# A change to a kernel

A Trainium2 kernel in raw Bass. Each change is traced through the code before it is run; then its result is given, and at the end why.

## The inputs

From the reference program:

~~~python
kernel_name = 'mk_gps_d1_gnn_r8_35c801'
~~~

The reference program's inputs, by name, type and shape:

~~~text
x: float32 [6250, 256]
src: int32 [200000]
dst: int32 [200000]
edge_type_20: int32 [200000]
edge_weight1: float32 [200000, 1]
L0_gnn_weight: float32 [20, 256, 256]
L0_mix_Wqkv: float32 [768, 256]
L0_mix_bqkv: float32 [768]
L0_mix_Wproj: float32 [256, 256]
L0_mix_bproj: float32 [256]
L0_mix_temperature: float32 [1, 8, 1, 1]
L0_ffn_W1: float32 [256, 1024]
L0_ffn_b1: float32 [1024]
L0_ffn_Wg: float32 [1024, 8]
L0_ffn_bg: float32 [8]
L0_ffn_Wd: float32 [8, 1024, 256]
L0_ffn_bd: float32 [8, 256]
~~~

## The kernel

This version passes the check below. Parts that the changes do not touch are left out, as marked.

~~~python
from contextlib import ExitStack
import numpy as np
import concourse.bass as bass
from concourse import mybir
# ... lines 5 to 10 stand in the diff
N, C = 6250, 256
KC = C // P
TILES = (N + P - 1) // P
NPAD = TILES * P
LAST = N - (TILES - 1) * P
LN_EPS = 1e-5
E, RELS = 200000, 20
GE = 4
GROUP = GE * P
WIN = 64
GPT = 4
GROUPS = 2 * GPT * TILES
CHUNKS = (GROUPS + P - 1) // P
COLS = GROUPS * GE
FULL_G, REST_E = E // GROUP, E % GROUP
WINDOWS = (N + WIN - 1) // WIN
AGG = N + WIN
assert GROUPS * GROUP >= E and FULL_G // P == CHUNKS - 1
HEADS, D = 8, 32
DV = D + 1
SHIFTS = D // 2
PAIRS = HEADS * SHIFTS * D
PT = PAIRS // P
# ... lines 34 to 38 left out
HID, EXP = 1024, 8
HC = HID // P
def after(eng, sem, value):
    if isinstance(value, int) and value <= 0:
        return
    eng.wait_ge(sem, value)
class Chain:
    def __init__(self, eng, sem, per=0):
        self.eng, self.sem, self.per, self.n, self.base = eng, sem, per, 0, 0
    def start(self, done):
        self.base, self.n = done * self.per, 0
    def end(self):
        assert self.n == self.per, (self.n, self.per)
    def mark(self, ins):
        self.n += 1
        ins.then_inc(self.sem, 1)
        return self.n
    def wait(self, n=None):
        self.eng.wait_ge(self.sem, self.base + (self.n if n is None else n))
    def __call__(self, ins):
        self.mark(ins)
        self.wait()
def loop(eng, body, first=1, last=TILES):
    body(first)
# ... lines 63 to 68 stand in the diff
    def __enter__(self):
        self.ctx.__enter__()
        return self
    def __exit__(self, *a):
        return self.ctx.__exit__(*a)
    def sb(self, name, shape, dt=F32):
        return self.ctx.enter_context(self.nc.sbuf_tensor(name, shape, dt))
    def ps(self, name, shape):
        return self.ctx.enter_context(self.nc.psum_tensor(name, shape, F32))
    def sem(self, name):
        return self.ctx.enter_context(self.nc.semaphore(name))
    def sems(self, name, n):
# ... lines 81 to 93 stand in the diff
        span = s.sb("e_span", [P, CHUNKS])
        wide = s.sb("e_wide", [P, 1])
        turned = s.ps("e_turned", [P, 2, GE, P])
        rows = s.ps("e_rows", [1, CHUNKS, P])
        count = s.ps("e_count", [1, 1])
        padded, loaded, ident_ready = s.sem("padded"), s.sem("loaded"), s.sem("ident_ready")
        ready, rows_ready, turned_sem, emptied = s.sem("ready"), s.sem("rows_ready"), s.sem("turned"), s.sem("emptied")
        steps = s.sem("dve_steps")
        block = s.block()
        named = {"src": src, "rel": rel, "dst": dst}
        def load(eng, out, a):
            eng.dma_start(out[:, 0:CHUNKS - 1, :],
                          a[0:(CHUNKS - 1) * P * GROUP].rearrange("(c g e) -> g c e", g=P, e=GROUP)).then_inc(loaded, 16)
            tail(eng, out[:, CHUNKS - 1, :], a)
        def tail(eng, out, a):
            g0, g1 = (CHUNKS - 1) * P, FULL_G
            eng.dma_start(out[0:g1 - g0, :], a[g0 * GROUP:g1 * GROUP].rearrange("(g e) -> g e", e=GROUP)).then_inc(loaded, 16)
            eng.dma_start(out[g1 - g0:g1 - g0 + 1, 0:REST_E], a[g1 * GROUP:E].rearrange("(g e) -> g e", g=1)).then_inc(loaded, 16)
        @block.sync
        def _(sp):
            sp.wait_ge(padded, 5)
            for k in ("dst", "src", "rel"):
# ... lines 116 to 121 stand in the diff
                nc.gpsimd.memset(raw[k][:, CHUNKS - 1, :], 0).then_inc(padded, 1)
            nc.gpsimd.memset(raw["dst"][:, CHUNKS - 1, :], N - 1).then_inc(padded, 1)
            nc.gpsimd.memset(top[:], 0).then_inc(padded, 1)
            nc.gpsimd.memset(nrm[:, CHUNKS - 1, :], 0.0).then_inc(padded, 1)
            nc.gpsimd.memset(keep.ident[:], 0.0).then_inc(ident_ready, 1)
            pool.wait_ge(ident_ready, 1)
            nc.gpsimd.affine_select(out=keep.ident[:], in_=keep.ident[:], compare_op=ALU.not_equal, fill=1.0,
                                    base=0, pattern=[[-1, P]], channel_multiplier=1).then_inc(ident_ready, 1)
# ... lines 130 to 136 stand in the diff
            v.wait_ge(loaded, 16 * 14)
            step.mark(nc.vector.tensor_copy(dstf[:], raw["dst"][:]))
            step.mark(nc.vector.tensor_copy(topf[:], top[:]))
            step.mark(nc.vector.tensor_scalar(idx[:], raw["src"][:], float(RELS), None, ALU.mult))
            step.wait()
            step.mark(nc.vector.tensor_tensor(idx[:], idx[:], raw["rel"][:], ALU.add))
            step.mark(nc.vector.tensor_reduce(low[:], dstf[:], AX_X, ALU.min))
            step.mark(nc.vector.tensor_reduce(high[:, 0:CHUNKS - 1], dstf[:, 0:CHUNKS - 1, :], AX_X, ALU.max))
            step.mark(nc.vector.tensor_reduce(high[:, CHUNKS - 1:CHUNKS], topf[:], AX_X, ALU.max))
            step.wait()
            step.mark(nc.vector.tensor_tensor(span[:], high[:], low[:], ALU.subtract))
            for c in range(CHUNKS):
                step.mark(nc.vector.tensor_scalar(dstf[:, c, :], dstf[:, c, :], low[:, c:c + 1], None, ALU.subtract))
            step.wait()
            step(nc.vector.tensor_scalar(span[:], span[:], float(WIN), None, ALU.is_ge))
            nc.vector.tensor_reduce(wide[:], span[:], AX_X, ALU.add).then_inc(ready, 1)
            v.wait_ge(rows_ready, 1)
            nc.vector.tensor_copy(keep.base[:], rows[:].rearrange("o c g -> o (c g)")[:, 0:GROUPS]).then_inc(emptied, 1)
            nc.vector.tensor_copy(keep.far[:], count[:]).then_inc(emptied, 1)
            n = 0
            for out in (keep.winT, keep.idxT, keep.nrmT):
                for c in range(CHUNKS):
                    g = min(P, GROUPS - c * P)
                    v.wait_ge(turned_sem, n + 1)
                    nc.vector.tensor_copy(out[:, c * P * GE:(c * P + g) * GE].rearrange("p (g j) -> p j g", j=GE),
                                          turned[:, n % 2, :, 0:g]).then_inc(emptied, 1)
                    n += 1
# ... lines 164 to 170 stand in the diff
            n = 0
            for a in (dstf, idx, nrm):
                for c in range(CHUNKS):
                    after(pe, emptied, n + 1 if n >= 2 else 0)
                    for j in range(GE):
                        last = nc.tensor.transpose(turned[:, n % 2, j, :], a[:, c, j * P:(j + 1) * P], keep.ident[:])
                    last.then_inc(turned_sem, 1)
# ... lines 178 to 271 stand in the diff
            with eng.Fori(1, TILES // 2) as i:
# ... lines 273 to 329 stand in the diff
        self.nc, self.keep, self.table, self.first = nc, keep, table, first
        self.counted = counted
        k = f"g_{tag}"
        self.rows = s.sb(f"{k}_rows", [P, GPT, GE, C])
        self.where = s.sb(f"{k}_where", [P, GPT, GE], I32)
        self.hot = s.sb(f"{k}_hot", [P, GPT, GE, WIN])
        self.node_regs = [nc.vector.alloc_register(f"{k}_node{j}") for j in range(GPT)]
        self.sum = s.ps(f"{k}_sum", [P, 2, 512])
        self.where_ready, self.pool_go = s.sem("where_ready"), s.sem("pool_go")
        self.equal_ready = s.sem("equal_ready")
        self.gathered = s.sems("gathered", GPT)
        self.hot_ready = s.sem("hot_ready")
        self.summed = s.sem("summed")
        self.added = s.sem("added")
    def cols(self, at, j=0, n=GPT * GE):
        return bass.ds((at - 1) * (GPT * GE) + (self.first + j) * GE, n)
    def pool_fetch(self, pool, i, at=None):
        at = i if at is None else at
        for j in range(GPT):
# ... lines 349 to 354 left out
            for t in range(GE):
                self.nc.gpsimd.indirect_dma_start(
                    self.rows[:, j, t, :], None, self.table,
                    bass.IndirectOffsetOnAxis(ap=self.where[:, j, t:t + 1], axis=0)).then_inc(self.gathered[j], 16)
    def vector_hot(self, v, i, at=None):
# ... lines 360 to 368 left out
        self.nc.vector.tensor_tensor(hot, hot, cols(self.keep.nrmT), ALU.mult).then_inc(self.hot_ready, 1)
        v.load(self.node_regs, self.keep.base[0:1, bass.ds((at - 1) * GPT + self.first, GPT)])
    def tensor_sum(self, pe, i, j):
# ... lines 372 to 379 left out
        last.then_inc(self.summed, 1)
    def vector_add(self, v, i, j):
        v.wait_ge(self.summed, GPT * (i - 1) + (j + 1))
        after(v, self.added, GPT * (i - 1) + j)
        node = v.snap(self.node_regs[j], min_val=0, max_val=N)
        self.nc.vector.tensor_tensor(self.keep.aggT[:, :, bass.ds(node, WIN)], self.keep.aggT[:, :, bass.ds(node, WIN)],
                                     self.sum[:, j % 2, 0:KC * WIN].rearrange("p (k w) -> p k w", w=WIN),
                                     ALU.add).then_inc(self.added, 1)
def heads(a, n):
    return a.rearrange("p (h d) -> p h d", d=n)
HP = HEADS // 2
DV2 = 2 * DV
RES = 2 * D
def pair_features(nc, out, z, hp, ready):
    a = z[:, 2 * hp:2 * hp + 2, :]
    part = a.ap[0]
    shifted = bass.AP(a.tensor, a.offset, [part, (DW, 2), (1, SHIFTS), (1, D)])
    plain = bass.AP(a.tensor, a.offset, [part, (DW, 2), (0, SHIFTS), (1, D)])
    n = 2 * SHIFTS * D
    nc.vector.tensor_tensor(out[:, hp * n:(hp + 1) * n].rearrange("p (h s d) -> p h s d", s=SHIFTS, d=D),
                            plain, shifted, ALU.mult).then_inc(ready, 1)
def rest_features(nc, out, z, ready):
    nc.vector.tensor_tensor(out[:, :, 0:D], z[:, :, 0:D], z[:, :, SHIFTS:DW], ALU.mult).then_inc(ready, 1)
    nc.vector.tensor_copy(out[:, :, D:RES], z[:, :, 0:D]).then_inc(ready, 1)
def root_inverse(nc, step, inv, sd, ss):
    step(nc.vector.reciprocal(inv[:], sd[:]))
# ... lines 406 to 413 stand in the diff
        xT = s.sb("m_xT", [P, KC, P])
        kv = s.sb("m_kv", [P, 2 * C])
        sq = s.sb("m_sq", [P, C])
        ss, sd, inv = (s.sb(f"m_{n}", [P, HEADS]) for n in ("ss", "sd", "inv"))
        kd = s.sb("m_kd", [P, HEADS, DW])
        kk = s.sb("m_kk", [P, PAIRS])
        kr = s.sb("m_kr", [P, HEADS, RES + 1])
        v1 = s.sb("m_v1", [P, HEADS, DV])
        proj = s.ps("m_proj", [P, 512])
        acc = s.ps("m_acc", [P, HP + 1, 512])
        x_ready, projected, kv_ready, squared = s.sem("x_ready"), s.sem("projected"), s.sem("kv_ready"), s.sem("squared")
        ss_ready, sd_ready, feats_ready, v_ready, multiplied = (s.sem(n) for n in (
            "ss_ready", "sd_ready", "feats_ready", "v_ready", "multiplied"))
        pairsT = s.sb("m_pairsT", [P, HP, 512])
        restT = s.sb("m_restT", [P, HP, 2 * RES])
        oneT = s.sb("m_oneT", [P, HP])
        zeroed, steps, kd_ready, emptied, turned = (s.sem(n) for n in ("zeroed", "dve_steps", "kd_ready", "emptied", "turned"))
        block = s.block()
        @block.gpsimd
        def _(pool):
            nc.gpsimd.memset(v1[:], 1.0).then_inc(zeroed, 1)
            nc.gpsimd.memset(kr[:], 1.0).then_inc(zeroed, 1)
            for a in (pairsT, restT, oneT, keep.mom, keep.momw):
                nc.gpsimd.memset(a[:], 0.0).then_inc(zeroed, 1)
            loop(pool, lambda i: g.pool_fetch(pool, i))
        @block.scalar
        def _(act):
            def tile(t):
                act.wait_ge(kv_ready, t)
                nc.scalar.activation(sq[:], kv[:, 0:C], ACT.Square).then_inc(squared, 1)
                act.wait_ge(ss_ready, t)
                nc.scalar.activation(sd[:], ss[:], ACT.Sqrt).then_inc(sd_ready, 1)
# ... lines 446 to 452 left out
        def _(v):
            step = Chain(v, steps, 5)
            def fix(t):
                after(v, projected, t - 1)
                nc.vector.tensor_scalar(xT[:], keep.xnT[:, :, bass.ds((t - 1) * P, P)], 1.0, None,
                                        ALU.mult).then_inc(x_ready, 1)
            def norm(t):
# ... lines 460 to 462 left out
                nc.vector.tensor_tensor(kv[:], proj[:], keep.bias_qkv[:, C:3 * C], ALU.add).then_inc(kv_ready, 1)
                v.wait_ge(squared, t)
                step(nc.vector.tensor_reduce(ss[:], heads(sq[:], D), AX_X, ALU.add))
                nc.vector.tensor_scalar(ss[:], ss[:], ROOT_EPS * ROOT_EPS, None, ALU.max).then_inc(ss_ready, 1)
                v.wait_ge(sd_ready, t)
                root_inverse(nc, step, inv, sd, ss)
                scaled = inv[:].rearrange("p (h o) -> p h o", o=1)
                for a, n in ((0, D), (D, SHIFTS)):
                    last = nc.vector.scalar_tensor_tensor(out=kd[:, :, a:a + n], in0=heads(kv[:, 0:C], D)[:, :, 0:n],
# ... lines 472 to 479 left out
            nc.vector.memset(keep.aggT[:], 0.0).then_inc(zeroed, 1)
# ... lines 481 to 486 left out
            def body(i):
# ... lines 488 to 493 left out
                for hp in range(HP):
                    if not is_last(i):
                        v.wait_ge(multiplied, HP * (i - 1) + (hp + 1))
# ... lines 497 to 499 left out
            v.wait_ge(multiplied, HP * TILES)
            for h2 in range(2):
                rows = slice(64 * h2, 64 * h2 + DV)
                rest = acc[rows, HP, 0:HP * (RES + 1)].rearrange("p (a f) -> p a f", f=RES + 1)
                nc.vector.tensor_copy(pairsT[rows], acc[rows, 0:HP, :]).then_inc(emptied, 1)
                nc.vector.tensor_copy(restT[rows, :, h2 * RES:(h2 + 1) * RES], rest[:, :, 0:RES]).then_inc(emptied, 1)
                nc.vector.tensor_copy(oneT[rows, :], rest[:, :, RES]).then_inc(emptied, 1)
            v.wait_ge(turned, 1)
            for h2 in range(2):
                src = slice(64 * h2, 64 * h2 + DV)
                dst = slice(DV * h2, DV * h2 + DV)
# ... lines 511 to 520 left out
        def _(pe):
            def project(t):
                pe.wait_ge(x_ready, t)
# ... lines 524 to 527 left out
            def multiply(i, hp):
                first = isinstance(i, int) and i == 1
                m = LAST if is_last(i) else P
                pe.wait_ge(feats_ready, 3 * HP * (i - 1) + 3 * (hp + 1))
                pe.wait_ge(v_ready, HP * (i - 1) + (hp + 1))
# ... lines 533 to 543 left out
            def body(i):
                for hp in range(HP):
                    multiply(i, hp)
                    if hp == 0 and not is_last(i):
                        project(i + 1)
                    g.tensor_sum(pe, i, hp)
            loop(pe, body)
            pe.wait_ge(emptied, 6)
# ... lines 552 to 556 left out
            last.then_inc(turned, 1)
FB = 4
# ... lines 559 to 561 left out
def readout(nc, keep, table, x, x1):
    with Scope(nc) as s:
        g = Gather(nc, s, keep, table, GPT * TILES, "queries")
        xT = s.sb("q_xT", [P, KC, P])
        xs = s.sb("q_x", [P, C])
        q = s.sb("q_q", [P, C])
        sq = s.sb("q_sq", [P, C])
        ss, sd, inv, ry = (s.sb(f"q_{n}", [P, HEADS]) for n in ("ss", "sd", "inv", "ry"))
# ... lines 570 to 577 left out
        turned = s.ps("q_turned", [P, 2, FB, P])
# ... lines 579 to 587 left out
        block = s.block()
# ... lines 589 to 591 left out
        def _(sp):
            def body(i):
                after(sp, res_ready, i - 1)
                if is_last(i):
                    sp.dma_start(xs[0:LAST, :], x[(TILES - 1) * P:N, :]).then_inc(x_loaded, 16)
                    sp.wait_ge(res_ready, i)
                    sp.dma_start(x1[(TILES - 1) * P:NPAD, :], res[:]).then_inc(stored, 16)
                else:
                    sp.dma_start(xs[:], x[bass.ds((i - 1) * P, P), :]).then_inc(x_loaded, 16)
                    sp.wait_ge(res_ready, i)
                    sp.dma_start(x1[bass.ds((i - 1) * P, P), :], res[:]).then_inc(stored, 16)
            loop(sp, body)
            sp.wait_ge(stored, TILES * 16)
        @block.gpsimd
        def _(pool):
            loop(pool, lambda i: g.pool_fetch(pool, i))
        @block.scalar
        def _(act):
            def square(t):
                act.wait_ge(q_ready, t)
                nc.scalar.activation(sq[:], q[:], ACT.Square).then_inc(squared, 1)
            def root(t):
                act.wait_ge(ss_ready, t)
                nc.scalar.activation(sd[:], ss[:], ACT.Sqrt).then_inc(sd_ready, 1)
# ... lines 616 to 618 left out
            def copy(i, b):
                act.wait_ge(turned_sem, FCH * (i - 1) + (b + 1))
                after(act, multiplied, FCH * (i - 1) + (b + 1 - RING))
                nc.scalar.copy(fT[:, b % RING], turned[:, b % 2]).then_inc(copied, 1)
            def body(i):
                for b in range(FCH):
                    copy(i, b)
                    if b == 2 and not is_last(i):
                        square(i + 1)
                        root(i + 1)
                    if b == 3 and not is_first(i):
                        copy_output(i - 1)
# ... lines 631 to 635 left out
        def _(v):
            step = Chain(v, steps, 6)
            def fix(t):
                after(v, projected, t - 1)
                nc.vector.tensor_scalar(xT[:], keep.xnT[:, :, bass.ds((t - 1) * P, P)], 1.0, None,
                                        ALU.mult).then_inc(x_ready, 1)
            def norm(t):
# ... lines 643 to 701 left out
        def _(pe):
# ... lines 703 to 708 left out
            def turn(i, b):
# ... lines 710 to 778 left out
def weights(nc, keep, wqkv, bqkv, wproj, bproj, temperature):
    with Scope(nc) as s:
        rows = 3 * C // P
        w = s.sb("w_qkv", [P, rows, C])
        wp = s.sb("w_proj", [P, KC, C])
        turned = s.ps("w_turned", [P, KC, 2, 512])
        loaded, turned_sem, factors = s.sem("loaded"), s.sem("turned"), s.sem("factors")
        block = s.block()
        @block.sync
        def _(sp):
            sp.dma_start(w[:], wqkv.rearrange("(r p) c -> p r c", p=P)).then_inc(loaded, 16)
            sp.dma_start(wp[:], wproj.rearrange("(r p) c -> p r c", p=P)).then_inc(loaded, 16)
            sp.dma_start(keep.bias_qkv[:], bqkv.partition_broadcast(P)).then_inc(loaded, 16)
            sp.dma_start(keep.bias_p[:], bproj.partition_broadcast(P)).then_inc(loaded, 16)
            sp.dma_start(keep.temp[:], temperature.rearrange("a h b c -> (a h b c)").partition_broadcast(P)).then_inc(loaded, 16)
        @block.tensor
        def _(pe):
            pe.wait_ge(loaded, 5 * 16)
            for k in range(KC):
                for r in range(rows):
                    nc.tensor.transpose(turned[:, k, r * P // 512, r * P % 512:r * P % 512 + P],
                                        w[:, r, k * P:(k + 1) * P], keep.ident[:])
                for r in range(KC):
                    last = nc.tensor.transpose(turned[:, k, 1, 256 + r * P:256 + (r + 1) * P],
                                               wp[:, r, k * P:(k + 1) * P], keep.ident[:])
            last.then_inc(turned_sem, 1)
# ... lines 805 to 819 left out
def far_edges(nc, keep, table):
    with Scope(nc) as s:
        g = Gather(nc, s, keep, table, 0, "far", counted=1)
        shifted, shift_seen = s.sem("shifted"), s.sem("shift_seen")
        block = s.block()
        steps = GROUPS // GPT
        def rounds(eng, body, before=None):
# ... lines 827 to 834 left out
        def _(pool):
            pool.sem_inc(g.where_ready, GPT)
            rounds(pool, lambda i, at: g.pool_fetch(pool, i, at))
# ... lines 838 to 848 left out
            def body(i, at):
                g.vector_hot(v, i, at)
                for j in range(GPT):
                    g.vector_add(v, i, j)
            rounds(v, body, shift)
        @block.tensor
        def _(pe):
            pe.sem_inc(g.summed, GPT)
            def body(i, at):
                for j in range(GPT):
                    g.tensor_sum(pe, i, j)
            rounds(pe, body)
def second_norm(nc, keep, x1, rows):
    with Scope(nc) as s:
        agg = s.sb("n_agg", [P, KC, LB * P])
        x1s = s.sb("n_x1", [P, LB, C])
        both = s.sb("n_both", [P, LB, 2, C])
        xc = s.sb("n_xc", [P, LB, C])
        total, var, sd, inv = (s.sb(f"n_{n}", [P, LB]) for n in ("total", "var", "sd", "inv"))
# ... lines 868 to 873 left out
        block = s.block()
# ... lines 875 to 879 left out
        def _(sp):
            def body(i):
                after(sp, x2_ready, i - 1)
                sp.dma_start(x1s[:], x1[batch(i), :].rearrange("(t p) c -> p t c", p=P)).then_inc(x1_loaded, 16)
                sp.wait_ge(xn_ready, i)
                sp.dma_start(rows_flat[batch(i), :].rearrange("(t p) c -> p t c", p=P),
                             both[:].rearrange("p t two c -> p t (two c)")).then_inc(stored, 16)
            loop(sp, body, last=batches)
            sp.wait_ge(stored, 16 * batches)
        @block.scalar
        def _(act):
            def body(i):
                act.wait_ge(xc_ready, i)
                after(act, xn_turned, i - 1)
                nc.scalar.activation(both[:, :, 0, :], xc[:], ACT.Square).then_inc(squared, 1)
                act.wait_ge(var_ready, i)
                nc.scalar.activation(sd[:], var[:], ACT.Sqrt).then_inc(sd_ready, 1)
            loop(act, body, last=batches)
        @block.vector
        def _(v):
            step = Chain(v, steps, 7)
            def wide(a):
                return a[:].rearrange("p (t o) -> p t o", o=1).broadcast_to([P, LB, C])
# ... lines 903 to 956 left out
DEEP, LEAD = 4, 2
assert SLOTS % DEEP == 0
def choose(nc, keep, Wd, W1, b1, Wg, bg, bd, order):
    with Scope(nc) as s:
# ... lines 961 to 970 left out
        first, start = s.sb("c_first", [P, EXP]), s.sb("c_start", [P, EXP])
        valid = s.sb("c_valid", [P, TILES])
        before = s.sb("c_before", [P, P])
# ... lines 974 to 988 left out
        half = LB * P // 2
# ... lines 990 to 993 left out
        block = s.block()
# ... lines 995 to 1042 left out
        def _(act):
            act.wait_ge(b1_turned, 1)
            nc.scalar.copy(keep.b1T[:], b1p[:, 0:HC]).then_inc(keep.b1_ready, 1)
            act.wait_ge(keep.b1_ready, 1)
            def body(i):
                for c in range(HC):
                    for q in range(2):
                        act.wait_ge(h_summed, 2 * HC * (i - 1) + (2 * c + q + 1))
                        if q == 0:
                            after(act, gated, HC * (i - 1) + (c - 1))
                        nc.scalar.activation(h[:, c % 2, q * half:(q + 1) * half], hp[:, c % 2, q, 0:half], ACT.Gelu,
                                             bias=keep.b1T[:, c:c + 1]).then_inc(h_ready, 1)
            loop(act, body, last=batches)
            act.wait_ge(shifted, 1)
            nc.scalar.activation(prob[:], logit[:], ACT.Exp).then_inc(exps, 1)
        @block.vector
        def _(v):
            v.wait_ge(loaded, 64)
            def body(i):
                v.wait_ge(gated, HC * i)
                shape = [P, LB, EXP]
                nc.vector.tensor_tensor(logit[:, bass.ds((i - 1) * LB, LB), :],
                                        lg[:, 0:LB * EXP].rearrange("p (t e) -> p t e", e=EXP),
                                        bgb[:].rearrange("p (o e) -> p o e", o=1).broadcast_to(shape),
                                        ALU.add).then_inc(logit_ready, 1)
# ... lines 1068 to 1103 left out
            total = upto[0:1, k, TILES - 1, :]
# ... lines 1105 to 1125 left out
        def _(pe):
            pe.wait_ge(loaded, 64)
            nc.tensor.transpose(b1p[:, 0:HC], b1r[:], keep.ident[0:HC, 0:HC]).then_inc(b1_turned, 1)
            def gate(i, c):
                pe.wait_ge(h_ready, 2 * HC * (i - 1) + 2 * (c + 1))
# ... lines 1131 to 1154 left out
def experts(nc, keep, rows, order, out):
    with Scope(nc) as s:
        om = s.sb("f_om", [P, DEEP, 2])
        node = s.sb("f_node", [P, DEEP, 1], I32)
        xs = s.sb("f_xs", [P, DEEP, 2 * C])
        xT = s.sb("f_xT", [P, KC, P])
# ... lines 1161 to 1163 left out
        turned = s.ps("f_turned", [P, 512])
        hp = s.ps("f_hp", [P, 2, 4, P])
        y = s.ps("f_y", [P, 2, 512])
        listed, gathered, stored = (s.sems(n, DEEP) for n in ("listed", "gathered", "stored"))
        node_ready, pool_go, turned_sem, xT_ready, h_summed, h_ready, y_ready, z_ready, res_ready = (s.sem(n) for n in (
            "node_ready", "pool_go", "turned", "xT_ready", "h_summed", "h_ready", "y_ready", "z_ready", "res_ready"))
        block = s.block()
# ... lines 1171 to 1183 left out
        def _(sp):
            def body(t, k, i):
                after(sp, res_ready, t - DEEP)
                off = sp.value_load(keep.offs[0:1, bass.ds(t - 1, 1)], min_val=0, max_val=EXP * REGION)
                sp.dma_start(om[:, k, :], order[bass.ds(off, P), :]).then_inc(listed[k], 16)
            slots(sp, body)
        @block.gpsimd
        def _(pool):
            def fetch(t, k, i):
# ... lines 1193 to 1198 left out
                nc.gpsimd.indirect_dma_start(xs[:, k, :], None, rows_flat,
                                             bass.IndirectOffsetOnAxis(ap=node[:, k, :], axis=0)).then_inc(gathered[k], 16)
            def body(t, k, i):
                if not (isinstance(t, int) and t > SLOTS - LEAD):
                    fetch(*ahead(t, k, i, LEAD))
                pool.wait_ge(res_ready, t)
                pool.sem_inc(pool_go, 1)
                nc.gpsimd.indirect_dma_start(out, bass.IndirectOffsetOnAxis(ap=node[:, k, :], axis=0), res[:, k, :], None,
                                             bounds_check=N - 1, oob_is_err=False).then_inc(stored[k], 16)
# ... lines 1208 to 1210 left out
            for k in range(DEEP):
                pool.wait_ge(stored[k], 16 * (SLOTS // DEEP))
        @block.scalar
        def _(act):
            def body(t, k, i):
                for b in range(2):
                    act.wait_ge(h_summed, 2 * (t - 1) + (b + 1))
                    if b == 0:
                        after(act, y_ready, t - 1)
                    for c in range(per):
                        n = b * per + c
                        nc.scalar.activation(h[:, n, :], hp[:, b, c, :], ACT.Gelu,
                                             bias=keep.b1T[:, n:n + 1]).then_inc(h_ready, 1)
            act.wait_ge(keep.b1_ready, 1)
            slots(act, body)
        @block.vector
        def _(v):
            def copy(t, k, i):
                v.wait_ge(turned_sem, t)
                after(v, h_summed, 2 * (t - 1))
                nc.vector.tensor_copy(xT[:].rearrange("p k n -> p (k n)"), turned[:, 0:C]).then_inc(xT_ready, 1)
            def body(t, k, i):
# ... lines 1233 to 1237 left out
                nc.vector.tensor_tensor(z[:], y[:, k % 2, 0:C], keep.bd[:, bass.ds(e * C, C)], ALU.add).then_inc(z_ready, 1)
# ... lines 1239 to 1241 left out
                nc.vector.scalar_tensor_tensor(out=res[:, k, :], in0=z[:], scalar=om[:, k, 1:2], in1=xs[:, k, C:2 * C],
                                               op0=ALU.mult, op1=ALU.add).then_inc(res_ready, 1)
            v.wait_ge(keep.wd_loaded, 16 * (HC + 1))
# ... lines 1245 to 1247 left out
        def _(pe):
            def turn(t, k, i):
                pe.wait_ge(gathered[k], 16 * i)
                after(pe, xT_ready, t - 1)
                for c in range(KC):
                    last = nc.tensor.transpose(turned[:, c * P:(c + 1) * P], xs[:, k, c * P:(c + 1) * P], keep.ident[:])
                last.then_inc(turned_sem, 1)
            def body(t, k, i):
# ... lines 1256 to 1268 left out
                for c in range(HC):
                    pe.wait_ge(h_ready, HC * (t - 1) + (c + 1))
                    last = nc.tensor.matmul(y[:, k % 2, 0:C], h[:, c, :], keep.wd[:, c, bass.ds(e * C, C)],
                                            start=(c == 0), stop=(c == HC - 1))
                last.then_inc(y_ready, 1)
            pe.wait_ge(keep.wd_loaded, 16 * (HC + 1))
            turn(1, 0, 1)
            slots(pe, body)
class Keep:
    pass
def build(nc, x, src, dst, edge_type_20, edge_weight1, L0_gnn_weight, L0_mix_Wqkv, L0_mix_bqkv, L0_mix_Wproj,
          L0_mix_bproj, L0_mix_temperature, L0_ffn_W1, L0_ffn_b1, L0_ffn_Wg, L0_ffn_bg, L0_ffn_Wd, L0_ffn_bd, out):
    table = nc.dram_tensor("table", (NPAD * RELS, C), F32, kind="Internal").ap()
    x1 = nc.dram_tensor("x1", (NPAD, C), F32, kind="Internal").ap()
    rows = nc.dram_tensor("rows", (NPAD, 2, C), F32, kind="Internal").ap()
    order = nc.dram_tensor("order", ((EXP + 1) * REGION, 2), F32, kind="Internal").ap()
    keep = Keep()
    with Scope(nc) as s:
# ... lines 1287 to 1323 stand in the diff
        experts(nc, keep, rows, order, out)
_INS = ['x', 'src', 'dst', 'edge_type_20', 'edge_weight1', 'L0_gnn_weight', 'L0_mix_Wqkv', 'L0_mix_bqkv',
        'L0_mix_Wproj', 'L0_mix_bproj', 'L0_mix_temperature', 'L0_ffn_W1', 'L0_ffn_b1', 'L0_ffn_Wg', 'L0_ffn_bg',
        'L0_ffn_Wd', 'L0_ffn_bd']
_OUTS = [((N, C), 'float32')]
def kernel(**inputs):
    import numpy as _np
    import concourse.bacc as _bacc
    from concourse import mybir as _mybir
    from concourse.bass_utils import run_bass_kernel_spmd as _run
    nc = _bacc.Bacc("TRN2", target_bir_lowering=False, num_devices=1)
    arrays, args = {}, []
# ... lines 1336 to 1346 left out
~~~

## The check

Each version is built for the chip and then run in the instruction-level simulator with its race detector on. The run must end, and the outputs must be finite and agree with the reference within bounds. A version can fail by a data race, a semaphore race, a deadlock, NaN or inf, wrong values, a read of memory that it has not written, or a refusal by the build. The simulator fills memory that was never written with NaN and refuses most reads of bytes that still belong to an earlier tile.

## Change 1, to the kernel above

~~~diff
--- before.py
+++ after.py
@@ -5,6 +5,7 @@
 ALU = mybir.AluOpType
 ACT = mybir.ActivationFunctionType
 F32 = mybir.dt.float32
+F32R = mybir.dt.float32r
 I32 = mybir.dt.int32
 AX_X = mybir.AxisListType.X
 P = 128
@@ -63,6 +64,8 @@
     with eng.Fori(first + 1, last) as i:
         body(i)
     body(last)
+def is_last(i):
+    return isinstance(i, int) and i == TILES
 class Scope:
     def __init__(self, nc):
         self.nc, self.ctx = nc, ExitStack()
@@ -81,13 +84,15 @@
         return [self.sem(f"{name}{i}") for i in range(n)]
     def block(self):
         return self.ctx.enter_context(self.nc.Block())
-def edges(nc, keep, src, dst, rel, norm):
+def edges(nc, keep, src, dst, rel, norm, weight):
     with Scope(nc) as s:
-        raw = {k: s.sb(f"e_{k}", [P, CHUNKS, GROUP], I32) for k in ("src", "rel", "dst")}
+        def room(n):
+            size = CHUNKS * GROUP
+            return keep.xnT[:].rearrange("p k n -> p (k n)")[:, n * size:(n + 1) * size]\
+                .rearrange("p (c e) -> p c e", e=GROUP)
+        raw = {k: room(n).bitcast(I32) for n, k in enumerate(("src", "rel", "dst"))}
         top = s.sb("e_top", [P, GROUP], I32)
-        nrm = s.sb("e_nrm", [P, CHUNKS, GROUP])
-        idx = s.sb("e_idx", [P, CHUNKS, GROUP])
-        dstf = s.sb("e_dstf", [P, CHUNKS, GROUP])
+        nrm, idx, dstf = room(3), room(4), room(5)
         topf = s.sb("e_topf", [P, GROUP])
         low = s.sb("e_low", [P, CHUNKS])
         high = s.sb("e_high", [P, CHUNKS])
@@ -116,6 +121,9 @@
                 load(sp, raw[k], named[k])
             tail(sp, top, dst)
             load(sp, nrm, norm)
+            for k in range(KC):
+                sp.dma_start(keep.weight[:, k],
+                             weight[:, k * P:(k + 1) * P, :].rearrange("r p o -> p r o")).then_inc(keep.w_loaded, 16)
         @block.gpsimd
         def _(pool):
             for k in ("src", "rel"):
@@ -130,7 +138,6 @@
             nc.gpsimd.iota(keep.offsets[:], [[1, WIN]], base=0, channel_multiplier=0,
                            allow_small_or_imprecise_dtypes=True).then_inc(ident_ready, 1)
             nc.gpsimd.memset(keep.ones[:], 1.0).then_inc(ident_ready, 1)
-            nc.gpsimd.memset(keep.eps[:], LN_EPS).then_inc(ident_ready, 1)
         @block.vector
         def _(v):
             step = Chain(v, steps)
@@ -164,7 +171,7 @@
         @block.tensor
         def _(pe):
             pe.wait_ge(ready, 1)
-            pe.wait_ge(ident_ready, 5)
+            pe.wait_ge(ident_ready, 4)
             for c in range(CHUNKS):
                 nc.tensor.matmul(rows[:, c, :], low[:, c:c + 1], keep.ident[:], start=True, stop=True)
             nc.tensor.matmul(count[:], wide[:], keep.ones[:, 0:1], start=True, stop=True).then_inc(rows_ready, 1)
@@ -178,94 +185,28 @@
                     n += 1
 LB = 7
 assert TILES % LB == 0
-def norm_x(nc, keep, x):
-    with Scope(nc) as s:
-        xs = s.sb("l_x", [P, LB, C])
-        sq = s.sb("l_sq", [P, LB, C])
-        total, var, sd, inv, root = (s.sb(f"l_{n}", [P, LB]) for n in ("total", "var", "sd", "inv", "root"))
-        turned = s.ps("l_turned", [P, LB, KC, P])
-        padded, loaded = s.sem("padded"), s.sem("loaded")
-        var_ready, sd_ready, xn_ready = s.sem("var_ready"), s.sem("sd_ready"), s.sem("xn_ready")
-        turned_sem, emptied, steps = s.sem("turned"), s.sem("emptied"), s.sem("dve_steps")
-        root_ready = s.sem("root_ready")
-        block = s.block()
-        steps_per = 8
-        @block.sync
-        def _(sp):
-            def body(i):
-                after(sp, turned_sem, i - 1)
-                if isinstance(i, int) and i == TILES // LB:
-                    first = (i - 1) * LB * P
-                    sp.dma_start(xs[:, 0:LB - 1, :], x[first:first + (LB - 1) * P, :]
-                                 .rearrange("(t p) c -> p t c", p=P)).then_inc(loaded, 16)
-                    sp.dma_start(xs[0:LAST, LB - 1, :], x[first + (LB - 1) * P:N, :]).then_inc(loaded, 16)
-                else:
-                    sp.dma_start(xs[:], x[bass.ds((i - 1) * (LB * P), LB * P), :]
-                                 .rearrange("(t p) c -> p t c", p=P)).then_inc(loaded, 16)
-            sp.wait_ge(padded, 1)
-            loop(sp, body, last=TILES // LB)
-        @block.scalar
-        def _(act):
-            def body(i):
-                act.wait_ge(var_ready, i)
-                nc.scalar.activation(sd[:], var[:], ACT.Sqrt).then_inc(sd_ready, 1)
-            loop(act, body, last=TILES // LB)
-        @block.vector
-        def _(v):
-            step = Chain(v, steps, steps_per)
-            def wide(a):
-                return a[:].rearrange("p (t o) -> p t o", o=1).broadcast_to([P, LB, C])
-            def body(i):
-                step.start(i - 1)
-                v.wait_ge(loaded, i * 16 if not (isinstance(i, int) and i == TILES // LB) else (i + 1) * 16)
-                step(nc.vector.tensor_reduce(total[:], xs[:], AX_X, ALU.add))
-                step(nc.vector.tensor_scalar(total[:], total[:], 1.0 / C, None, ALU.mult))
-                step(nc.vector.tensor_tensor(xs[:], xs[:], wide(total), ALU.subtract))
-                step(nc.vector.tensor_tensor(sq[:], xs[:], xs[:], ALU.mult))
-                step(nc.vector.tensor_reduce(var[:], sq[:], AX_X, ALU.add))
-                nc.vector.tensor_scalar(var[:], var[:], 1.0 / C, LN_EPS, ALU.mult, ALU.add).then_inc(var_ready, 1)
-                v.wait_ge(sd_ready, i)
-                step(nc.vector.reciprocal(inv[:], sd[:]))
-                v.wait_ge(var_ready, i)
-                step(nc.vector.tensor_tensor(inv[:], inv[:], var[:], ALU.mult))
-                nc.vector.tensor_tensor(root[:], inv[:], sd[:], ALU.add).then_inc(root_ready, 1)
-                v.wait_ge(root_ready, i)
-                step(nc.vector.reciprocal(root[:], root[:]))
-                nc.vector.scalar_tensor_tensor(out=xs[:], in0=xs[:], scalar=2.0, in1=wide(root), op0=ALU.mult,
-                                               op1=ALU.mult).then_inc(xn_ready, 1)
-                step.end()
-                v.wait_ge(turned_sem, i)
-                for k in range(KC):
-                    nc.vector.tensor_scalar(keep.xnT[:, k, bass.ds((i - 1) * (LB * P), LB * P)]
-                                            .rearrange("p (t n) -> p t n", n=P),
-                                            turned[:, :, k, :], 1.0, None, ALU.mult).then_inc(emptied, 1)
-            nc.vector.memset(xs[:], 0.0).then_inc(padded, 1)
-            loop(v, body, last=TILES // LB)
-        @block.tensor
-        def _(pe):
-            def body(i):
-                pe.wait_ge(xn_ready, i)
-                after(pe, emptied, KC * (i - 1))
-                for t in range(LB):
-                    for k in range(KC):
-                        last = nc.tensor.transpose(turned[:, t, k, :], xs[:, t, k * P:(k + 1) * P], keep.ident[:])
-                last.then_inc(turned_sem, 1)
-            loop(pe, body, last=TILES // LB)
 CH = 10
 RPC = RELS // CH
 BANKS = 5
-def relations(nc, keep, weight, table):
+def relations(nc, keep, x, table):
     with Scope(nc) as s:
-        w = s.sb("r_w", [P, KC, RELS, C])
-        xT = s.sb("r_xT", [P, 2, KC, P])
+        xs = s.sb("r_x", [P, 2, C])
+        sq = s.sb("r_sq", [P, C])
+        total, var, sd, inv = (s.sb(f"r_{n}", [P, 1]) for n in ("total", "var", "sd", "inv"))
+        xT = s.sb("r_xT", [P, 2, 2, KC, P], F32R)
+        w_high, w_low = (s.sb(f"r_w_{n}", [P, KC, RELS, C], F32R) for n in ("high", "low"))
         rows = keep.aggT[:].rearrange("p k n -> p (k n)")[:, 0:2 * RELS * C].rearrange("p (b c) -> p b c", b=2)
         acc = s.ps("r_acc", [P, BANKS, 512])
-        w_loaded, stored = s.sem("w_loaded"), s.sems("stored", 2)
-        x_ready = s.sem("x_ready")
-        summed, emptied = s.sem("summed"), s.sems("emptied", 2)
-        half = CH // 2
+        turned = s.ps("r_turned", [P, 512])
+        loaded, stored, emptied = s.sems("x_loaded", 2), s.sems("stored", 2), s.sems("emptied", 2)
+        (high_ready, w_ready, xc_ready, squared, var_ready, sd_ready, xn_ready, turned_sem, xT_high, xT_low,
+         summed, steps) = (s.sem(n) for n in (
+             "w_high_ready", "w_ready", "xc_ready", "squared", "var_ready", "sd_ready", "xn_ready", "turned",
+             "xT_high", "xT_low", "summed", "dve_steps"))
         block = s.block()
         out = table.rearrange("(n r) c -> n (r c)", r=RELS)
+        half = CH // 2
+        step = Chain(nc.vector, steps, 7)
         def pairs(eng, body):
             body(1, 0, 1)
             body(2, 1, 1)
@@ -273,57 +214,130 @@
                 for k in range(2):
                     body(2 * i + (k + 1), k, i + 1)
             body(TILES, 0, TILES // 2 + 1)
-        def evacuate(eng, copy, mine):
+        def piece(a, c):
+            return a[:, :, c * RPC:(c + 1) * RPC, :]
+        def empty(eng, copy, n, k, i, c):
+            eng.wait_ge(summed, CH * (n - 1) + (c + 1))
+            if c < 2:
+                after(eng, stored[k], (i - 1) * 16)
+            copy(rows[:, k, c * 512:(c + 1) * 512], acc[:, c % BANKS, :]).then_inc(emptied[c % 2], 1)
+        @block.gpsimd
+        def _(pool):
             def body(n, k, i):
-                for c in mine:
-                    eng.wait_ge(summed, CH * (n - 1) + (c + 1))
-                    if c == mine[0]:
-                        after(eng, stored[k], (i - 1) * 16)
-                    copy(rows[:, k, c * 512:(c + 1) * 512], acc[:, c % BANKS, :]).then_inc(emptied[c % 2], 1)
-            return body
+                after(pool, turned_sem, n - 2)
+                if is_last(n):
+                    pool.dma_start(xs[0:LAST, k, :], x[(n - 1) * P:N, :]).then_inc(loaded[k], 16)
+                else:
+                    pool.dma_start(xs[:, k, :], x[bass.ds((n - 1) * P, P), :]).then_inc(loaded[k], 16)
+            pairs(pool, body)
         @block.sync
         def _(sp):
-            for k in range(KC):
-                sp.dma_start(w[:, k], weight[:, k * P:(k + 1) * P, :].rearrange("r p o -> p r o")).then_inc(w_loaded, 16)
             def body(n, k, i):
                 sp.wait_ge(emptied[0], half * n)
                 sp.wait_ge(emptied[1], half * n)
-                first = (n - 1) * P
-                dst = out[first:first + P, :] if isinstance(n, int) else out[bass.ds(first, P), :]
-                sp.dma_start(dst, rows[:, k, :]).then_inc(stored[k], 16)
+                sp.dma_start(out[bass.ds((n - 1) * P, P), :], rows[:, k, :]).then_inc(stored[k], 16)
             pairs(sp, body)
             sp.wait_ge(stored[0], (TILES // 2 + 1) * 16)
             sp.wait_ge(stored[1], (TILES // 2) * 16)
         @block.scalar
         def _(act):
-            pairs(act, evacuate(act, nc.scalar.copy, list(range(0, CH, 2))))
+            def square(n, k):
+                act.wait_ge(xc_ready, n)
+                nc.scalar.activation(sq[:], xs[:, k, :], ACT.Square).then_inc(squared, 1)
+            def root(n):
+                act.wait_ge(var_ready, n)
+                nc.scalar.activation(sd[:], var[:], ACT.Sqrt).then_inc(sd_ready, 1)
+            def split(n, k):
+                act.wait_ge(turned_sem, n)
+                after(act, summed, CH * (n - 2))
+                nc.scalar.copy(xT[:, k, 0].rearrange("p c n -> p (c n)"), turned[:, 0:C]).then_inc(xT_high, 1)
+            act.wait_ge(keep.w_loaded, 16 * KC)
+            square(1, 0)
+            root(1)
+            for c in range(CH):
+                nc.scalar.copy(piece(w_high, c), piece(keep.weight, c)).then_inc(high_ready, 1)
+            split(1, 0)
+            def body(n, k, i):
+                for c in range(0, CH, 2):
+                    empty(act, nc.scalar.copy, n, k, i, c)
+                    if is_last(n):
+                        continue
+                    if c == 2:
+                        square(n + 1, 1 - k)
+                    if c == 4:
+                        root(n + 1)
+                    if c == 6:
+                        split(n + 1, 1 - k)
+            pairs(act, body)
         @block.vector
         def _(v):
-            empty = evacuate(v, nc.vector.tensor_copy, list(range(1, CH, 2)))
-            def fix(n, k):
-                after(v, summed, CH * (n - 2))
-                nc.vector.tensor_scalar(xT[:, k], keep.xnT[:, :, bass.ds((n - 1) * P, P)], 1.0, None,
-                                        ALU.mult).then_inc(x_ready, 1)
+            def centre(n, k, i):
+                v.wait_ge(loaded[k], 16 * i)
+                step.start(n - 1)
+                step(nc.vector.tensor_reduce(total[:], xs[:, k, :], AX_X, ALU.add))
+                step(nc.vector.tensor_scalar(total[:], total[:], 1.0 / C, None, ALU.mult))
+                nc.vector.tensor_scalar(xs[:, k, :], xs[:, k, :], total[:], None, ALU.subtract).then_inc(xc_ready, 1)
+            def normalise(n, k):
+                v.wait_ge(squared, n)
+                step(nc.vector.tensor_reduce(var[:], sq[:], AX_X, ALU.add))
+                nc.vector.tensor_scalar(var[:], var[:], 1.0 / C, LN_EPS, ALU.mult, ALU.add).then_inc(var_ready, 1)
+                v.wait_ge(sd_ready, n)
+                root_inverse(nc, step, inv, sd, var)
+                step.end()
+                nc.vector.tensor_scalar(xs[:, k, :], xs[:, k, :], inv[:], 2.0, ALU.mult, ALU.mult).then_inc(xn_ready, 1)
+            def split(n, k):
+                v.wait_ge(xT_high, n)
+                nc.vector.tensor_scalar(keep.xnT[:, :, bass.ds((n - 1) * P, P)],
+                                        turned[:, 0:C].rearrange("p (k n) -> p k n", k=KC), 1.0, None,
+                                        ALU.mult)
+                nc.vector.tensor_tensor(xT[:, k, 1], turned[:, 0:C].rearrange("p (k n) -> p k n", k=KC),
+                                        xT[:, k, 0].bitcast(F32), ALU.subtract).then_inc(xT_low, 1)
+            centre(1, 0, 1)
+            normalise(1, 0)
+            v.wait_ge(keep.w_loaded, 16 * KC)
+            for c in range(CH):
+                v.wait_ge(high_ready, c + 1)
+                nc.vector.tensor_tensor(piece(w_low, c), piece(keep.weight, c), piece(w_high, c).bitcast(F32),
+                                        ALU.subtract).then_inc(w_ready, 1)
+            split(1, 0)
             def body(n, k, i):
-                if not (isinstance(n, int) and n == TILES):
-                    fix(n + 1, 1 - k)
-                empty(n, k, i)
-            fix(1, 0)
+                for c in range(1, CH, 2):
+                    empty(v, nc.vector.tensor_copy, n, k, i, c)
+                    if is_last(n):
+                        continue
+                    if c == 1:
+                        centre(n + 1, 1 - k, i + k)
+                    if c == 3:
+                        normalise(n + 1, 1 - k)
+                    if c == 7:
+                        split(n + 1, 1 - k)
             pairs(v, body)
         @block.tensor
         def _(pe):
-            pe.wait_ge(w_loaded, 16 * KC)
+            def turn(n, k):
+                pe.wait_ge(xn_ready, n)
+                after(pe, xT_low, n - 1)
+                for c in range(KC):
+                    last = nc.tensor.transpose(turned[:, c * P:(c + 1) * P], xs[:, k, c * P:(c + 1) * P], keep.ident[:])
+                last.then_inc(turned_sem, 1)
             def body(n, k, i):
+                pe.wait_ge(xT_high, n)
+                pe.wait_ge(xT_low, n)
                 for c in range(CH):
-                    if c == 0:
-                        pe.wait_ge(x_ready, n)
+                    if isinstance(n, int) and n == 1:
+                        pe.wait_ge(w_ready, c + 1)
                     old = (c - BANKS) % CH
                     after(pe, emptied[old % 2], half * (n - 2 if c < BANKS else n - 1) + (old // 2 + 1))
-                    for kc in range(KC):
-                        last = nc.tensor.matmul(acc[:, c % BANKS, :], xT[:, k, kc, :],
+                    products = [(a, w, kc) for a, w in ((0, w_high), (0, w_low), (1, w_high))
+                                for kc in range(KC)]
+                    for m, (a, w, kc) in enumerate(products):
+                        last = nc.tensor.matmul(acc[:, c % BANKS, :], xT[:, k, a, kc, :],
                                                 w[:, kc, c * RPC:(c + 1) * RPC, :].rearrange("p r o -> p (r o)"),
-                                                start=(kc == 0), stop=(kc == KC - 1))
+                                                start=(m == 0), stop=(m == len(products) - 1))
                     last.then_inc(summed, 1)
+                    if c == 6 and not is_last(n):
+                        turn(n + 1, 1 - k)
+            turn(1, 0)
             pairs(pe, body)
 class Gather:
     def __init__(self, nc, s, keep, table, first, tag, counted=0):
@@ -406,8 +420,6 @@
     step(nc.vector.tensor_tensor(inv[:], inv[:], ss[:], ALU.mult))
     step(nc.vector.tensor_tensor(inv[:], inv[:], sd[:], ALU.add))
     step(nc.vector.reciprocal(inv[:], inv[:]))
-def is_last(i):
-    return isinstance(i, int) and i == TILES
 def moments(nc, keep, table):
     with Scope(nc) as s:
         g = Gather(nc, s, keep, table, 0, "keys")
@@ -1287,37 +1299,37 @@
         keep.ident = s.sb("k_ident", [P, P])
         keep.offsets = s.sb("k_offsets", [P, WIN])
         keep.ones = s.sb("k_ones", [P, P])
-        keep.eps = s.sb("k_eps", [P, 1])
         keep.idxT = s.sb("k_idxT", [P, COLS], I32)
         keep.winT = s.sb("k_winT", [P, COLS])
         keep.nrmT = s.sb("k_nrmT", [P, COLS])
         keep.base = s.sb("k_base", [1, GROUPS], I32)
         keep.far = s.sb("k_far", [1, 1], I32)
-        keep.wT = s.sb("k_wT", [P, KC, 3 * C])
-        keep.wpT = s.sb("k_wpT", [P, KC, C])
-        keep.bias_qkv = s.sb("k_bias_qkv", [P, 3 * C])
-        keep.bias_p = s.sb("k_bias_p", [P, C])
-        keep.temp = s.sb("k_temp", [P, HEADS])
-        keep.factor = s.sb("k_factor", [P, 3])
-        keep.mom = s.sb("k_mom", [P, PT, DV2])
-        keep.momw = s.sb("k_momw", [P, HP, DV2])
-        keep.mom1 = s.sb("k_mom1", [1, HEADS * DV])
-        edges(nc, keep, src, dst, edge_type_20, edge_weight1.rearrange("e o -> (e o)"))
-        weights(nc, keep, L0_mix_Wqkv, L0_mix_bqkv, L0_mix_Wproj, L0_mix_bproj, L0_mix_temperature)
-        keep.w1 = s.sb("k_w1", [P, KC, HID])
-        keep.b1T = s.sb("k_b1T", [P, HC])
         keep.which = s.sb("k_which", [1, SLOTS], I32)
         keep.offs = s.sb("k_offs", [1, SLOTS], I32)
-        keep.wd_loaded, keep.b1_ready = s.sem("wd_loaded"), s.sem("b1_ready")
+        keep.w_loaded, keep.wd_loaded, keep.b1_ready = s.sem("w_loaded"), s.sem("wd_loaded"), s.sem("b1_ready")
         keep.xnT = s.sb("k_xnT", [P, KC, NPAD])
         with Scope(nc) as t:
             keep.aggT = t.sb("k_aggT", [P, KC, AGG])
-            norm_x(nc, keep, x)
-            relations(nc, keep, L0_gnn_weight, table)
+            keep.weight = keep.aggT[:].rearrange("p k n -> p (k n)")[:, 0:KC * RELS * C]\
+                .rearrange("p (k r c) -> p k r c", k=KC, c=C)
+            edges(nc, keep, src, dst, edge_type_20, edge_weight1.rearrange("e o -> (e o)"), L0_gnn_weight)
+            relations(nc, keep, x, table)
+            keep.wT = t.sb("k_wT", [P, KC, 3 * C])
+            keep.wpT = t.sb("k_wpT", [P, KC, C])
+            keep.bias_qkv = t.sb("k_bias_qkv", [P, 3 * C])
+            keep.bias_p = t.sb("k_bias_p", [P, C])
+            keep.temp = t.sb("k_temp", [P, HEADS])
+            keep.factor = t.sb("k_factor", [P, 3])
+            keep.mom = t.sb("k_mom", [P, PT, DV2])
+            keep.momw = t.sb("k_momw", [P, HP, DV2])
+            keep.mom1 = t.sb("k_mom1", [1, HEADS * DV])
+            weights(nc, keep, L0_mix_Wqkv, L0_mix_bqkv, L0_mix_Wproj, L0_mix_bproj, L0_mix_temperature)
             moments(nc, keep, table)
             readout(nc, keep, table, x, x1)
             far_edges(nc, keep, table)
             second_norm(nc, keep, x1, rows)
+        keep.w1 = s.sb("k_w1", [P, KC, HID])
+        keep.b1T = s.sb("k_b1T", [P, HC])
         keep.wd = s.sb("k_wd", [P, HC, EXP * C])
         keep.bd = s.sb("k_bd", [P, EXP * C])
         choose(nc, keep, L0_ffn_Wd, L0_ffn_W1, L0_ffn_b1, L0_ffn_Wg, L0_ffn_bg, L0_ffn_bd, order)
~~~

### Trace

1. Hunks in order.
 - `F32R` is added, and `is_last` moves up.
 - `edges`: `raw`, `nrm`, `idx`, `dstf` become views of `keep.xnT`. Two weight DMAs go to `keep.weight` with `keep.w_loaded`. The `keep.eps` memset goes, and the `ident_ready` wait falls 5→4.
 - `norm_x` is removed.
 - `relations` is rewritten: `xs`, `sq`, statistics, `xT` and `w_high`/`w_low` in F32R, one more PSUM bank `turned`, and fourteen or so semaphores. The layer norm runs inside, and three products are summed per `kc`.
 - `build`: `edges` moves into scope `t`, `keep.weight` aliases `aggT`, the mix weights are allocated after `relations`, and `w1`/`b1T` after `t`.

2. Views in `edges`. TILES = 49, GROUPS = 392, CHUNKS = 4, so size = 4·512 = 2048. Six rooms end at 12288, and xnT has 2·6272 = 12544 elements per partition. The rooms are disjoint. xnT is allocated before `edges` in the new `build`. The sync wait `padded, 5` matches src, rel, dst, top, nrm. The DMAs on `loaded` are 3·3 + 2 + 3 = 14, still `16 * 14`; the weight DMAs use another semaphore. Do four increments of `ident_ready` remain? memset ident, affine_select, iota, ones: four. Closed.

3. `keep.weight` takes 2·20·256 = 10240 of aggT's 2·6314 = 12628 elements. It is filled by two DMAs, 32 counts in all; both readers wait `16 * KC` = 32, the full total, as the Trainium skill demands of DMA semaphores. The semaphore lives in the outer scope, so it outlasts the `edges` block.

4. `rows` in `relations` is the same 10240 elements of aggT. Can an output overwrite weights not yet split? Tile 1, k = 0, chunk c writes elements c·512 to c·512+511, which is weight[k=0, r=2c, 2c+1], part of `piece(c)`. That write waits `summed` ≥ c+1; PE issues chunk c after `w_ready, c + 1`; that follows the DVE read of piece c, which follows `high_ready`, the ScalarE read. Tile 2 writes the second half, whose pieces are read in the same w_ready series, all ten of which PE has passed in tile 1. Closed by `pe.wait_ge(w_ready, c + 1)`.

5. SBUF at `relations`, bytes per partition: ident 512, offsets 256, ones 512, three COLS tables 3·6272 = 18816, base 1568, far up to 32: 21696. xnT 50176 and aggT 50512 bring 122384. xs 2048, sq 1024, four small ones up to 128, xT 2·2·2·128·4 = 4096, w_high and w_low 2·40960 = 81920: 211600. The limit is about 208 KiB, leaving about 1,200 for `which` and `offs`, 8·SLOTS bytes. SLOTS is left out; up to about 150 fits, and 49 tiles with 8 experts points to about 56 to 60. It fits narrowly. Later, the mix weights (about 23 KB) come after the 82 KB is freed. PSUM: acc 5 banks + turned 1 = 6 of 8.

6. `pairs`: bodies 1, 2; the loop with i = 1..23 gives n = 3..48; last (49, 0, 25). Loads: pool waits `turned_sem` ≥ n−2 before refilling slot k. DVE waits `loaded[k]` 16·i; `centre(n + 1, 1 - k, i + k)` gives (2,1,1), (3,0,2), and from n = 48 (i=24, k=1): (49,0,25). Right. At n = 49 only 106 rows are loaded; rows 106 to 127 of slot 0 hold tile 47's normalised values, so they were written and are finite.

7. DVE chain: `centre` makes 2 steps, `normalise` 1 + 4: 7, matching `Chain(..., 7)`. Read-after-write without its own wait: xs after `subtract` is read again after `squared`, which follows `xc_ready`. var after the in-place op is read after `sd_ready`, which follows `var_ready`. inv is covered by the chain wait. Overwrites: sq for n+1 is written after `xc_ready` n+1, issued after the earlier reduce was waited for. sd waits `var_ready` n+1, after the earlier chain. Closed.

8. `split` on DVE: the first instruction, to `keep.xnT`, has no increment; only the second has `then_inc(xT_low, 1)`. Can PE overwrite `turned` while the first still reads it? `turn(n+1)` waits `xT_low` ≥ n. The skill calls VectorE strict FIFO, and both instructions stream the same 256 elements on all partitions, so the first read ends before the second's completion. ScalarE's read precedes through `xT_high`, so no two engines read that bank at once. The xnT write has no reader in this block; the next reader is DVE's `fix` in `moments`, after a block end and `weights`. Closed by strict FIFO for `turned`.

9. xT reuse: ScalarE writes xT[k,0] for n after `summed` ≥ 10·(n−2), i.e. tile n−2 is finished. DVE writes xT[k,1] after `xT_high` n, so it inherits that. PE reads after both counts. w_high is reached through w_ready, which follows high_ready.

10. Deadlock, tile n steady: DVE c=1, centre; ScalarE c=2, square; DVE c=3, normalise, gives var_ready then waits sd_ready; ScalarE c=4, root, needs `summed` chunk 4, whose bank was freed by chunk 9 of n−1. PE chunks 5 and 6 need chunks 0 and 1 emptied, both done before these waits. PE after c=6 runs `turn(n+1)`: xn_ready comes from DVE c=3, xT_low n from the earlier tile. ScalarE c=6 split waits for that turn. PE chunk 7 needs chunk 2, chunk 8 needs chunk 3: both emptied. DVE c=7 split waits xT_high. No cycle. Start: root(1) and normalise(1) cross once, then high_ready, w_ready, turn(1), split(1). Each is met.
 Bank counts: c=0, n=2: old 5, 5·0+3 = 3 on `emptied[1]`, which is chunk 5 of tile 1. Right. End: stored 25·16 and 24·16 match.

11. Operand legality: the subtract reads one PSUM input and one SBUF input of quadrant 0. GpSimd here only issues DMAs to SBUF. F32R operands come from ScalarE and DVE outputs, not raw DMA; both matmul sides are F32R, N = 512, one bank. high·high + high·low + low·high restores nearly fp32 accuracy. How strictly the build treats F32R the Trainium skill does not say. Scale: 2·inv with inv = 1/(sd + var/sd) is the inverse root.

12. Moved names: `wT`, `bias_qkv` and others are allocated before `weights` fills them. `w1` and `b1T` precede `choose`, whose signature takes W1 and b1; its load lines are left out. Any reader of `keep.eps` would be in omitted lines; printed norms use the LN_EPS immediate.

13. No fault has been found. The riskiest access is `rows` overwriting the aliased weights, closed by the w_ready → summed order; the narrow SBUF margin and F32R legality are the remaining doubt. The forecast is a pass.

Verdict before the run: it passes the check (chance of passing: 80 in 100).

### Result

The version passed the check.

## Why change 1 passed

A near version failed with a data race:

~~~text
PsumBankConflict: PSUM bank conflict (core 0): DVE READ(r_turned) and the earlier Activation READ(r_turned) both use PSUM bank 5, partitions 0-31, and nothing orders them: the earlier instruction is Activation instruction #13 and engine DVE is only synchronized with Activation instructions through #12.
Prior Instruction I-315 : ACT TensorCopy wait:S[turned]>=1 out=[dt.float32r@r_xT_set:[[1024, 128], [1, 256]]] in=[dt.float32@r_turned_set:[[512, 128], [1, 256]]]  update:S[xT_high]++1
[cut]
~~~

From that version to this one:

~~~diff
--- before.py
+++ after.py
@@ -200,8 +200,8 @@
         turned = s.ps("r_turned", [P, 512])
         loaded, stored, emptied = s.sems("x_loaded", 2), s.sems("stored", 2), s.sems("emptied", 2)
-        (high_ready, w_ready, xc_ready, squared, var_ready, sd_ready, xn_ready, turned_sem, xT_high, xT_low, xn_kept,
+        (high_ready, w_ready, xc_ready, squared, var_ready, sd_ready, xn_ready, turned_sem, xT_high, xT_low,
          summed, steps) = (s.sem(n) for n in (
              "w_high_ready", "w_ready", "xc_ready", "squared", "var_ready", "sd_ready", "xn_ready", "turned",
-             "xT_high", "xT_low", "xn_kept", "summed", "dve_steps"))
+             "xT_high", "xT_low", "summed", "dve_steps"))
         block = s.block()
         out = table.rearrange("(n r) c -> n (r c)", r=RELS)
@@ -287,9 +287,8 @@
                 nc.vector.tensor_scalar(xs[:, k, :], xs[:, k, :], inv[:], 2.0, ALU.mult, ALU.mult).then_inc(xn_ready, 1)
             def split(n, k):
-                v.wait_ge(turned_sem, n)
+                v.wait_ge(xT_high, n)
                 nc.vector.tensor_scalar(keep.xnT[:, :, bass.ds((n - 1) * P, P)],
                                         turned[:, 0:C].rearrange("p (k n) -> p k n", k=KC), 1.0, None,
-                                        ALU.mult).then_inc(xn_kept, 1)
-                v.wait_ge(xT_high, n)
+                                        ALU.mult)
                 nc.vector.tensor_tensor(xT[:, k, 1], turned[:, 0:C].rearrange("p (k n) -> p k n", k=KC),
                                         xT[:, k, 0].bitcast(F32), ALU.subtract).then_inc(xT_low, 1)
@@ -318,6 +317,4 @@
             def turn(n, k):
                 pe.wait_ge(xn_ready, n)
-                after(pe, xn_kept, n - 1)
-                after(pe, xT_high, n - 1)
                 after(pe, xT_low, n - 1)
                 for c in range(KC):
~~~

The place most easily broken is PSUM tensor `turned` in `relations`, one bank read by two engines. ScalarE copies `turned[:, 0:C]` into `xT[:, k, 0]` and increments `xT_high`; VectorE reads the same columns twice, once for `keep.xnT` and once for the subtraction.

In this version `split` on VectorE opens with `v.wait_ge(xT_high, n)`, so both VectorE reads come after the ScalarE read completes. PE writes the bank again only after `after(pe, xT_low, n - 1)`, and `xT_low` is raised by the last VectorE read.

The near version waited only `v.wait_ge(turned_sem, n)` before the first VectorE read and put the `xT_high` wait after it. Its message names that pair: a DVE read and I-315, the ACT copy that waits `S[turned]>=1`, both on PSUM bank 5, unordered.

The rule is in the PSUM page of the Trainium skill and in the message: two engines may not touch one bank and quadrant at once, reads against reads included.

The passing version also drops `xn_kept`. The first VectorE read is then covered by the later `xT_low` increment on the same engine, which the skill calls strict FIFO.

On a chip. No chip run of this version is shown, and a pass in the simulator leaves that open.

The trace in hindsight. The forecast was right. Step 8 decided it: it placed ScalarE's read ahead of both VectorE reads "through `xT_high`" and PE's next write behind `xT_low`; the first of these is the order the near version lacked.

Checked: step 1 miscounts the semaphores of `relations`, which makes eighteen, three pairs and twelve single ones, and not "fourteen or so"; nothing rests on that count. 

The pass settles, for build and simulator, the open doubt on F32R operands, and bears out step 8 on the unincremented `keep.xnT` write. It also settles the narrow SBUF total of step 5, which rested on a guess at SLOTS because its definition is left out. Step 12 left readers of `keep.eps` and the `choose` loads to omitted lines.

To carry over. When two engines read one PSUM bank and quadrant, check that a wait orders the two reads themselves; a shared wait on the producer leaves them free to meet in the bank.
